# A change to a kernel

A Trainium2 kernel in raw Bass. Each change is traced through the code before it is run; then its result is given, and at the end why.

## The inputs

From the reference program:

~~~python
kernel_name = 'mk_hybrid_d1_jaxref_r8_364c13'
~~~

The reference program's inputs, by name, type and shape:

~~~text
L0_attn_a_x: float32 [4, 512, 512]
L0_attn_a_w1: float32 [512, 512]
L0_attn_a_w2: float32 [512, 512]
L0_attn_a_b2: float32 [512]
L0_attn_a_sparse_mask: float32 [512, 512]
L0_attn_b_Wqkv: float32 [512, 384]
L0_attn_b_bqkv: float32 [384]
L0_attn_b_Wo: float32 [128, 512]
L0_attn_b_bo: float32 [512]
L0_ffn_weight: float32 [512, 512]
L0_ffn_bias: float32 [512]
L0_ffn_centroids: float32 [64, 512]
L0_ffn_assignments: int32 [512]
~~~

## The kernel

This version passes the check below. Parts that the changes do not touch are left out, as marked.

~~~python
from contextlib import ExitStack
import concourse.bass as bass
from concourse import mybir
F32 = mybir.dt.float32
F32R = mybir.dt.float32r
I32 = mybir.dt.int32
ALU = mybir.AluOpType
ACT = mybir.ActivationFunctionType
AX = mybir.AxisListType
P = 128
NB, S, D = 4, 512, 512
TPB = S // P
NT = NB * TPB
KC = D // P
DH = D // 4
NC = 64
EPS = 1e-5
THRESHOLD = 0.01
INV_TEMPERATURE = 10.0
SCALE = float(DH) ** -0.5
T_BANKS = 4
M_BANKS = 4
FREED_BY_VECTOR = ("attn", "q", "k", "pv", "wo")
def schedule():
    o = []
    def step(*s):
        o.append(s)
    def transposed(what, b, t):
        step("T", what, b, t)
        step("lo", what, b, t)
    def residual(what, stage, b, t):
        step(what, "", b, t)
        step("stats", stage, b, t)
        step("norm", stage, b, t)
    for c in range(KC):
        step("T", "w2", 0, c)
        step("w1", "", 0, c)
        step("lo", "w2", 0, c)
    for t in range(TPB):
        step("stats", 1, 0, t)
        step("norm", 1, 0, t)
        step("M", "attn", 0, t)
        if t:
            step("split_attn", "", 0, t - 1)
            transposed("x1", 0, t - 1)
        step("mask_attn", "", 0, t)
    step("biases", "", 0, 0)
    transposed("x1", 0, TPB - 1)
    step("split_attn", "", 0, TPB - 1)
    for t in range(TPB):
        step("stats", 1, 1, t)
        step("norm", 1, 1, t)
        step("T", "ffn", 0, t)
        step("M", "y1", 0, t)
        step("lo", "ffn", 0, t)
        if t:
            transposed("x1", 1, t - 1)
            residual("x1", 2, 0, t - 1)
    transposed("cen", 0, 0)
    transposed("x1", 1, TPB - 1)
    for b in range(1, NB):
        for t in range(TPB):
            ahead = t + (b > 1)
            if ahead < TPB:
                step("T", "x2", b - 1, ahead)
            step("M", "y1", b, t)
            if t:
                residual("x1", 2, b, t - 1)
            elif b == 1:
                residual("x1", 2, 0, TPB - 1)
            if ahead < TPB:
                step("lo", "x2", b - 1, ahead)
            if b + 1 < NB:
                step("stats", 1, b + 1, t)
                step("norm", 1, b + 1, t)
        step("M", "cl2", b - 1, 0)
        residual("x1", 2, b, TPB - 1)
        if b + 1 < NB:
            for t in range(TPB):
                step("T", "x1", b + 1, t)
                if t == TPB - 1:
                    step("T", "x2", b, 0)
                step("M", "dn2", b - 1, t)
                step("lo", "x1", b + 1, t)
                if t == TPB - 1:
                    step("lo", "x2", b, 0)
                if t == 0:
                    step("T", "tc2", b - 1, 0)
                    step("logit2", "", b - 1, 0)
                if t == 2:
                    step("prob2", "", b - 1, 0)
    clustered(step, transposed, 2, "x3")
    for t in range(TPB):
        residual("x2", 3, 0, t)
        transposed("x3", 0, t)
    for b in range(NB):
        step("M", "q", b, 0)
        if b:
            transposed("x4", b - 1, 0)
        step("M", "k", b, 0)
        step("lo_q", "", b, 0)
        if b:
            transposed("x4", b - 1, 1)
        step("M", "v", b, 0)
        step("lo_k", "", b, 0)
        if b:
            transposed("x4", b - 1, 2)
            transposed("x4", b - 1, 3)
        for t in range(TPB):
            step("M", "sc", b, t)
            step("exp", "", b, t)
            if t == 1:
                transposed("v", b, 0)
        if b:
            step("M", "cl4", b - 1, 0)
        for t in range(TPB):
            step("T", "p", b, t)
            if b and (b < NB - 1 or t < 1) and t < TPB - 1:
                step("M", "dn4", b - 1, t)
            step("lo", "p", b, t)
            if b and t == 1:
                step("T", "tc4", b - 1, 0)
                step("logit4", "", b - 1, 0)
            if b and t == 2:
                step("prob4", "", b - 1, 0)
            if b + 1 < NB:
                residual("x2", 3, b + 1, t)
                if t:
                    transposed("x3", b + 1, t - 1)
        step("M", "pv", b, 0)
        if b + 1 < NB:
            step("T", "x3", b + 1, TPB - 1)
            if b:
                step("M", "dn4", b - 1, TPB - 1)
            step("lo", "x3", b + 1, TPB - 1)
        step("lo_o", "", b, 0)
        for t in range(TPB):
            step("M", "wo", b, t)
        for t in range(TPB):
            residual("x3", 4, b, t)
    clustered(step, transposed, 4, None)
    for n in range(NT):
        step("out", "", *divmod(n if n < NT - 2 * TPB else NT - 3 * TPB + n if n < NT - TPB else n - TPB, TPB))
    return o
def clustered(step, transposed, stage, following):
    b, what = NB - 1, f"x{stage}"
    dense, clusters = f"dn{stage}", f"cl{stage}"
    if stage == 4:
        step("M", dense, b - 1, 1)
    for t in range(TPB):
        if stage == 2 and t < 2:
            step("M", dense, b - 1, t)
        transposed(what, b, t)
        if stage == 2 and t == 1:
            step("T", "tc2", b - 1, 0)
            step("logit2", "", b - 1, 0)
            step("prob2", "", b - 1, 0)
    step("M", clusters, b, 0)
    step("M", dense, b, 0)
    step("T", f"tc{stage}", b, 0)
    step(f"logit{stage}", "", b, 0)
    step("M", dense, b, 1)
    step(f"prob{stage}", "", b, 0)
    step("M", dense, b, 2)
    step(f"best{stage}", "", 0, 0)
    step("M", dense, b, 3)
    step(f"mask{stage}", "", 0, 0)
    step("M", dense, b - 1, 2)
    step("M", dense, b - 1, 3)
def masked_by_vector(kind, _, b, t):
    return b * TPB + t < TPB and t % 2 == 0 if kind == "x2" else t % TPB == 2
def program(nc, x_d, w1_d, w2_d, b2_d, sparse_d, wqkv_d, bqkv_d, wo_d, bo_d, ffn_d, fb_d, cen_d,
            assign_d, out_d):
    STEPS = schedule()
    T_AT = {}
    M_AT = {}
# ... lines 177 to 181 left out
        if s[0] in ("mask2", "mask4"):
            M_AT[s[0], 0, 0] = len(M_AT)
        if s[0] == "M":
            M_AT[s[1:]] = len(M_AT)
    M_JOBS = list(M_AT)
    STAT_AT = {s[1:]: n for n, s in enumerate([s for s in STEPS if s[0] == "stats"])}
    MASK_AT = {s: n for n, s in enumerate([s for s in STEPS if s[0] in ("x2", "out") and not masked_by_vector(*s)])}
    NORM_AT = {s[1:]: n for n, s in enumerate([s for s in STEPS if s[0] == "norm"])}
    HI_JOBS = [j for j in T_AT if j[0] not in ("tc2", "tc4", "best2", "best4")]
    HI_AT = {j: n for n, j in enumerate(HI_JOBS)}
    SOFT = [(s[0][-1], s[2]) for s in STEPS if s[0] in ("logit2", "logit4")]
    assert list(T_AT.values()) == [T_AT[j] for j in [
        (s[1:] if s[0] == "lo" else ("tc" + s[0][-1], s[2], 0) if s[0] in ("logit2", "logit4") else (s[0], 0, 0))
        for s in STEPS if s[0] in ("lo", "logit2", "logit4", "best2", "best4")]]
    ctx = ExitStack()
    with ctx:
        def sb(name, shape, dt=F32):
            return ctx.enter_context(nc.sbuf_tensor(name, shape, dt))
        def sem(name):
            return ctx.enter_context(nc.semaphore(name))
# ... lines 202 to 212 left out
        w1_hi, w1_lo = even_hi, even_lo
        w2t_hi = sb("w2t_hi", [P, KC, D], F32R)
        w2t_lo = sb("w2t_lo", [P, KC, D], F32R)
# ... lines 216 to 246 left out
        onehot = sb("onehot", [P, D], F32R)
# ... lines 248 to 254 left out
        bias1 = sb("bias1", [P, D], F32R)
        bias2 = sb("bias2", [P, D], F32R)
        bias_raw = y_tok[0:33, 0:2, :]
# ... lines 258 to 273 left out
        t_bank = [ctx.enter_context(nc.psum_tensor(f"t_bank{i}", [P, 512], F32)) for i in range(T_BANKS)]
        m_bank = [ctx.enter_context(nc.psum_tensor(f"m_bank{i}", [P, 512], F32)) for i in range(M_BANKS)]
        ld = {k: sem("ld_" + k) for k in ("w2", "w1", "sparse", "x0", "x1", "x2", "x3", "ffn", "cen",
                                          "wqkv", "wo", "small", "bias")}
        consts = sem("consts")
# ... lines 279 to 285 left out
        stats_done = sem("stats_done")
# ... lines 287 to 289 left out
        w1_split = sem("w1_split")
        attn_hi_done = sem("attn_hi_done")
        attn_split = sem("attn_split")
        bias_split = sem("bias_split")
        late_split = sem("late_split")
        x1_done = sem("x1_done")
        x2_done = sem("x2_done")
        out_done = sem("out_done")
        bo_added = sem("bo_added")
        y_masked = sem("y_masked")
# ... lines 300 to 304 left out
        onehot_done = sem("onehot_done")
        chain = sem("chain")
        pchain = sem("pchain")
        stored = sem("stored")
        def m_freed(m):
            dve = M_JOBS[m][0] in FREED_BY_VECTOR
            n = sum((j[0] in FREED_BY_VECTOR) == dve for j in M_JOBS[:m + 1])
            return (m_dve if dve else m_act), n
        def feat(tensor, t):
            return tensor[:, :, t * P:(t + 1) * P]
        def clustered_in(b):
            return (odd_hi, odd_lo) if b == NB - 1 else (even_hi, even_lo)
        def f32(ap):
            return ap.bitcast(F32)
# ... lines 319 to 333 left out
        def bank_view(what, bank):
            if what == "cen":
                return bank[:, 0:KC * NC].rearrange("p (k c) -> p k c", k=KC)
            if what in ("w2", "ffn", "v"):
                return bank[:, :]
            return bank[:, :].rearrange("p (k c) -> p k c", k=KC)
        block = ctx.enter_context(nc.Block())
        @block.sync
        def _(sp):
            rows_of = lambda d: d.rearrange("(c p) n -> p c n", p=P)
            def load_x(b):
                sp.dma_start(x_tok[:, b * TPB:(b + 1) * TPB, :], rows_of(x_d[b])).then_inc(ld[f"x{b}"], 16)
            sp.dma_start(w2_raw[:, :, :], rows_of(w2_d)).then_inc(ld["w2"], 16)
            sp.dma_start(w1_raw[:, :, :], rows_of(w1_d)).then_inc(ld["w1"], 16)
            load_x(0)
            sp.dma_start(sparse, rows_of(sparse_d)).then_inc(ld["sparse"], 16)
            sp.dma_start(cen_raw, cen_d).then_inc(ld["cen"], 16)
            sp.wait_ge(t_done, T_AT["w2", 0, KC - 1] + 1)
            sp.dma_start(ffn_raw[:, :, :], rows_of(ffn_d)).then_inc(ld["ffn"], 16)
            load_x(1)
            sp.wait_ge(attn_split, KC)
            sp.dma_start(wo_raw, wo_d).then_inc(ld["wo"], 16)
            sp.dma_start(wqkv_raw, rows_of(wqkv_d)).then_inc(ld["wqkv"], 16)
            load_x(2)
            load_x(3)
            outs = [b * TPB + t for kind, _, b, t in STEPS if kind == "out"]
            for at, n in enumerate(outs):
                sp.wait_ge(out_done, at + 1)
                sp.dma_start(out_d[n // TPB, (n % TPB) * P:(n % TPB + 1) * P, :], x_tok[:, n, :]).then_inc(stored, 16)
            sp.wait_ge(stored, 16 * NT)
        @block.gpsimd
        def _(pool):
            pchained = [0]
            def link(ins):
                pchained[0] += 1
                ins.then_inc(pchain, 1)
                pool.wait_ge(pchain, pchained[0])
            pool.memset(ident[:, :], 0.0).then_inc(pchain, 1)
            pchained[0] += 1
            pool.wait_ge(pchain, 1)
            pool.affine_select(out=ident[:, :], in_=ident[:, :], compare_op=ALU.not_equal, fill=1.0,
                               base=0, pattern=[[-1, P]], channel_multiplier=1).then_inc(consts, 1)
            pool.memset(half[:, :], -0.5).then_inc(consts, 1)
            pool.memset(f32(ones[:, :]), 1.0).then_inc(consts, 1)
            pool.memset(f32(bias1[:, :]), 0.0).then_inc(consts, 1)
            pool.memset(f32(bias2[:, :]), 0.0).then_inc(consts, 1)
            pool.memset(f32(csel[:, :]), 0.0).then_inc(consts, 1)
            pool.memset(best[:, :, :], 0.0).then_inc(consts, 1)
            pool.iota(cluster[:, :], pattern=[[0, 1]], base=0, channel_multiplier=1,
                      allow_small_or_imprecise_dtypes=True).then_inc(consts, 1)
            pieces = [("hi", c) for c in range(KC + 1)] + [("lo", c) for c in range(KC + 1)]
            def split_late(part, c):
                if (part, c) == ("hi", 0):
                    pool.wait_ge(ld["wqkv"], 16)
                    pool.wait_ge(ld["wo"], 16)
                if (part, c) == ("lo", 0):
                    pool.wait_ge(late_split, KC + 1)
                raw = wo_raw if c == KC else wqkv_raw[:, c, :]
                hi = wo_hi[:, :] if c == KC else wqkv_hi[:, c, :]
                lo = wo_lo[:, :] if c == KC else wqkv_lo[:, c, :]
                if part == "hi":
                    pool.tensor_copy(hi, raw).then_inc(late_split, 1)
                else:
                    pool.tensor_tensor(lo, raw, f32(hi), ALU.subtract).then_inc(late_split, 1)
            for kind, what, b, t in STEPS:
                n = b * TPB + t
                if kind == "stats":
                    at = STAT_AT[what, b, t]
                    i = (what - 1) * NT + n
                    pool.wait_ge(stats_done, at + 1)
                    link(pool.tensor_scalar(ve[:, i:i + 1], mv[:, i, 1:2], EPS, None, ALU.add))
                    link(pool.tensor_tensor(rstd[:, i:i + 1], ve[:, i:i + 1], half[:, :], ALU.pow))
                    pool.tensor_scalar(nbias[:, i:i + 1], mv[:, i, 0:1], rstd[:, i:i + 1], -1.0, ALU.mult,
                                       ALU.mult).then_inc(rstd_done, 1)
                    if (what == 2 and b >= 1 or what == 1 and b >= 2) and pieces:
                        split_late(*pieces.pop(0))
                elif (kind, what, b, t) in MASK_AT:
                    last = "mask2" if kind == "x2" else "mask4"
                    pool.wait_ge(*m_freed(M_AT[last, 0, 0]))
                    pool.wait_ge(*m_freed(M_AT["dn2" if kind == "x2" else "dn4", b, t]))
                    pool.tensor_tensor(y_tok[:, n, :], y_tok[:, n, :], rows[:, :], ALU.mult).then_inc(y_masked, 1)
                elif kind == "norm" and what == 3:
                    pool.wait_ge(norm_done, NORM_AT[3, b, t] + 1)
                    if n == 0:
                        pool.wait_ge(ld["bias"], 16)
                    pool.tensor_tensor(x_tok[:, n, :], x_tok[:, n, :], bo[:, :], ALU.add).then_inc(bo_added, 1)
        @block.scalar
        def _(act):
            act.dma_start(bias_raw[0:1, 0, :], b2_d.rearrange("(a n) -> a n", a=1)).then_inc(ld["small"], 16)
            act.dma_start(bias_raw[32:33, 0, :], b2_d.rearrange("(a n) -> a n", a=1)).then_inc(ld["small"], 16)
            act.dma_start(bias_raw[0:1, 1, :], fb_d.rearrange("(a n) -> a n", a=1)).then_inc(ld["small"], 16)
            act.dma_start(bias_raw[32:33, 1, :], fb_d.rearrange("(a n) -> a n", a=1)).then_inc(ld["small"], 16)
            act.dma_start(bqkv[:, :], bqkv_d.rearrange("(j p) -> p j", p=P),
                          allow_slow_non_contiguous=True).then_inc(ld["small"], 16)
            act.dma_start(assign, assign_d.rearrange("(a n) -> a n", a=1).broadcast_to([P, D])).then_inc(ld["small"], 16)
            act.dma_start(bo[:, :], bo_d.rearrange("(a n) -> a n", a=1).broadcast_to([P, D])).then_inc(ld["bias"], 16)
            for kind, what, b, t in STEPS:
                n = b * TPB + t
                if kind == "w1":
                    if t == 0:
                        act.wait_ge(ld["w1"], 16)
                    act.activation(w1_hi[:, t, :], w1_raw[:, t, :], ACT.Copy).then_inc(w1_hi_done, 1)
                elif kind == "norm":
                    i = (what - 1) * NT + n
# ... lines 438 to 441 left out
                    elif what >= 3:
                        act.wait_ge(t_done, T_AT[f"x{what - 2}", NB - 1, t] + 1)
                    act.activation(dst[:, t, :], x_tok[:, n, :], ACT.Identity, bias=nbias[:, i:i + 1],
                                   scale=rstd[:, i:i + 1]).then_inc(norm_done, 1)
# ... lines 446 to 468 left out
                elif kind == "M" and what != "attn" and what != "wo":
# ... lines 470 to 492 left out
                    elif what in ("q", "k"):
# ... lines 494 to 496 left out
                        if b == 0 and what == "q":
                            act.wait_ge(ld["small"], 96)
                        act.activation((q_hi, k_hi)[j], bank[:, :], ACT.Identity,
                                       bias=bqkv[:, j:j + 1]).then_inc(m_hi, 1)
                    elif what == "v":
                        if b:
                            act.wait_ge(t_done, T_AT["v", b - 1, 0] + 1)
                        else:
                            act.wait_ge(late_split, 2 * KC + 2)
                        act.activation(vt[:, :], bank[:, :], ACT.Identity, bias=bqkv[:, 2:3]).then_inc(m_act, 1)
                    elif what == "pv":
                        if b:
# ... lines 509 to 519 left out
                    act.activation(ce[:, :, :], cl[:, :, :], ACT.Exp, scale=INV_TEMPERATURE).then_inc(c_exp, 1)
                elif kind in ("mask2", "mask4"):
                    m = M_AT[kind, 0, 0]
                    act.wait_ge(m_done, m + 1)
                    if kind == "mask4":
                        act.wait_ge(y_masked, sum(s[0] == "x2" for s in MASK_AT))
                    act.activation(rows[:, :], m_bank[m % M_BANKS][:, :], ACT.Copy).then_inc(m_act, 1)
        @block.vector
        def _(dve):
            chained = [0]
            def link(ins):
                chained[0] += 1
                ins.then_inc(chain, 1)
                dve.wait_ge(chain, chained[0])
            for kind, what, b, t in STEPS:
                n = b * TPB + t
                if kind == "lo":
                    j = T_AT[what, b, t]
                    hi, lo = split_of(what, b, t)
                    dve.wait_ge(t_hi, HI_AT[what, b, t] + 1)
                    dve.tensor_tensor(lo, bank_view(what, t_bank[j % T_BANKS]), f32(hi), ALU.subtract).then_inc(t_free, 1)
                elif kind == "stats":
                    i = (what - 1) * NT + n
                    at = STAT_AT[what, b, t]
                    if what == 1:
                        dve.wait_ge(ld[f"x{b}"], 16)
                    elif what == 4:
                        dve.wait_ge(*m_freed(M_AT["wo", b, t]))
                    else:
                        dve.wait_ge((x1_done, x2_done)[what - 2], n + 1)
                    link(dve.bn_stats(st[:, at % 2, :], x_tok[:, n, :]))
                    dve.bn_aggr(mv[:, i, :], st[:, at % 2, :]).then_inc(stats_done, 1)
                elif kind == "w1":
                    dve.wait_ge(w1_hi_done, t + 1)
                    dve.tensor_tensor(w1_lo[:, t, :], w1_raw[:, t, :], f32(w1_hi[:, t, :]),
                                      ALU.subtract).then_inc(w1_split, 1)
                elif kind == "mask_attn":
                    m = M_AT["attn", 0, t]
                    if t == 0:
                        dve.wait_ge(ld["sparse"], 16)
                    dve.wait_ge(m_done, m + 1)
                    dve.tensor_tensor(attn_f[:, t, :], m_bank[m % M_BANKS][:, :], sparse[:, t, :],
                                      ALU.mult).then_inc(m_dve, 1)
                elif kind == "split_attn":
                    dve.wait_ge(attn_hi_done, t + 1)
                    dve.tensor_tensor(attn_lo[:, t, :], attn_f[:, t, :], f32(attn_hi[:, t, :]),
                                      ALU.subtract).then_inc(attn_split, 1)
                elif kind == "biases":
                    dve.wait_ge(ld["small"], 96)
                    dve.wait_ge(consts, 8)
                    for j, bias in enumerate((bias1, bias2)):
                        link(dve.tensor_copy(bias[0:1, :], bias_raw[0:1, j, :]))
                        link(dve.tensor_copy(bias[32:33, :], bias_raw[32:33, j, :]))
                        link(dve.tensor_tensor(bias[32:33, :], bias_raw[32:33, j, :], f32(bias[32:33, :]),
                                               ALU.subtract))
                    dve.tensor_scalar(onehot[:, :], assign, cluster[:, 0:1], None, ALU.is_equal)\
                       .then_inc(bias_split, 1)
                elif kind == "x1":
                    dve.wait_ge(*m_freed(M_AT["y1", b, t]))
                    dve.tensor_tensor(x_tok[:, n, :], x_tok[:, n, :], gelu[:, n % 2, :], ALU.add).then_inc(x1_done, 1)
                elif kind in ("x2", "out"):
                    late = kind == "out"
                    if masked_by_vector(kind, what, b, t):
                        dve.wait_ge(*m_freed(M_AT["mask4" if late else "mask2", 0, 0]))
                        dve.wait_ge(*m_freed(M_AT["dn4" if late else "dn2", b, t]))
                        link(dve.tensor_tensor(y_tok[:, n, :], y_tok[:, n, :], rows[:, :], ALU.mult))
                    else:
                        dve.wait_ge(y_masked, MASK_AT[kind, what, b, t] + 1)
                    dve.scalar_tensor_tensor(out=x_tok[:, n, :], in0=y_tok[:, n, :], scalar=qsel[:, int(late), n:n + 1],
                                             in1=x_tok[:, n, :], op0=ALU.mult, op1=ALU.add)\
                       .then_inc(out_done if late else x2_done, 1)
                elif kind in ("lo_q", "lo_k"):
                    c = ("lo_q", "lo_k").index(kind)
                    m = M_AT["qk"[c], b, 0]
                    hi, lo = ((q_hi, q_lo), (k_hi, k_lo))[c]
                    dve.wait_ge(m_hi, 3 * b + c + 1)
                    dve.scalar_tensor_tensor(out=lo, in0=m_bank[m % M_BANKS][:, :], scalar=bqkv[:, c:c + 1],
                                             in1=f32(hi), op0=ALU.add, op1=ALU.subtract).then_inc(m_dve, 1)
                elif kind == "lo_o":
                    m = M_AT["pv", b, 0]
                    dve.wait_ge(m_hi, 3 * b + 3)
                    dve.tensor_tensor(o_lo, m_bank[m % M_BANKS][:, :], f32(o_hi), ALU.subtract).then_inc(m_dve, 1)
                elif kind == "exp":
                    m = M_AT["sc", b, t]
                    dve.wait_ge(m_done, m + 1)
                    link(dve.tensor_reduce(out=mx[:, n:n + 1], in_=m_bank[m % M_BANKS][:, :], op=ALU.max, axis=AX.X))
                    dve.tensor_scalar(nmx[:, n:n + 1], mx[:, n:n + 1], -SCALE, None, ALU.mult).then_inc(max_done, 1)
                elif kind == "x3":
                    m = M_AT["wo", b, t]
                    dve.wait_ge(*m_freed(M_AT["sc", b, t]))
                    link(dve.reciprocal(rden[:, n:n + 1], den[:, n:n + 1]))
                    dve.wait_ge(m_done, m + 1)
                    dve.wait_ge(bo_added, n + 1)
                    dve.scalar_tensor_tensor(out=x_tok[:, n, :], in0=m_bank[m % M_BANKS][:, :],
                                             scalar=rden[:, n:n + 1], in1=x_tok[:, n, :],
                                             op0=ALU.mult, op1=ALU.add).then_inc(m_dve, 1)
                elif kind in ("logit2", "logit4"):
                    tc = T_AT["tc" + kind[-1], b, 0]
                    at = SOFT.index((kind[-1], b))
# ... lines 619 to 625 left out
                    dve.tensor_tensor(cl[:, :, :], cl[:, :, :], cmx[:, :].unsqueeze(2).broadcast_to([P, TPB, NC]),
                                      ALU.subtract).then_inc(c_shift, 1)
                elif kind in ("prob2", "prob4"):
                    at = SOFT.index((kind[-1], b))
# ... lines 630 to 648 left out
                    dve.wait_ge(t_free, tm + 1)
                    dve.tensor_scalar(csel[0:NC, :], csel1[:, :].broadcast_to([NC, P]), THRESHOLD, None,
                                      ALU.is_gt).then_inc(csel_done, 1)
        @block.tensor
        def _(pe):
            pe.wait_ge(consts, 8)
            def products(bank, pairs, bias=None):
                count = 3 * len(pairs) + (bias is not None)
                n = 0
                for (a_hi, a_lo), (w_hi, w_lo) in pairs:
                    for a, w in ((a_hi, w_hi), (a_lo, w_hi), (a_hi, w_lo)):
                        ins = pe.matmul(bank[:, :], a, w, start=(n == 0), stop=(n == count - 1))
                        n += 1
                if bias is not None:
                    ins = pe.matmul(bank[:, :], ones[:, :], bias[:, :], start=False, stop=True)
                return ins
            def t_free_for(j):
                if j >= T_BANKS:
                    pe.wait_ge(t_free, j - T_BANKS + 1)
                return t_bank[j % T_BANKS]
            def m_free_for(m):
                if m >= M_BANKS:
                    pe.wait_ge(*m_freed(m - M_BANKS))
                return m_bank[m % M_BANKS]
            def split_ready(what, b, t):
                pe.wait_ge(t_free, T_AT[what, b, t] + 1)
            for kind, what, b, t in STEPS:
                n = b * TPB + t
                if kind == "T":
                    j = T_AT[what, b, t]
                    bank = t_free_for(j)
                    if what in ("x1", "x2", "x3", "x4"):
                        stage = int(what[1])
                        src = (xn_odd, xn_even)[(stage - 1) % 2][:, t, :]
                        pe.wait_ge(norm_done, NORM_AT[stage, b, t] + 1)
                        blocks = [src[:, c * P:(c + 1) * P] for c in range(KC)]
                    elif what in ("w2", "ffn"):
                        raw = w2_raw if what == "w2" else ffn_raw
                        if t == 0:
                            pe.wait_ge(ld[what], 16)
                        blocks = [raw[:, c, t * P:(t + 1) * P] for c in range(KC)]
                    elif what == "cen":
                        pe.wait_ge(ld["cen"], 16)
                        blocks = [cen_raw[:, c * P:(c + 1) * P] for c in range(KC)]
                    elif what == "v":
                        pe.wait_ge(*m_freed(M_AT["v", b, 0]))
                        blocks = [vt[:, c * P:(c + 1) * P] for c in range(KC)]
                    elif what == "p":
                        pe.wait_ge(*m_freed(M_AT["sc", b, t]))
                        blocks = [p_tok[:, t, c * P:(c + 1) * P] for c in range(KC)]
                    else:
                        pe.wait_ge(*m_freed(M_AT["cl" + what[-1], b, 0]))
                        blocks = [lg[:, c * P:(c + 1) * P] for c in range(TPB)]
                    for c, blk in enumerate(blocks):
                        r = blk.shape[0]
                        ins = pe.transpose(bank[:, c * r:(c + 1) * r], blk, ident[0:r, 0:r])
                    ins.then_inc(t_done, 1)
                elif kind == "M":
                    m = M_AT[what, b, t]
                    bank = m_free_for(m)
                    cols = slice(t * P, (t + 1) * P)
                    if what == "attn":
                        if t == 0:
                            pe.wait_ge(w1_split, KC)
                            split_ready("w2", 0, KC - 1)
                        ins = products(bank, [((w1_hi[:, c, cols], w1_lo[:, c, cols]),
                                               (w2t_hi[:, c, :], w2t_lo[:, c, :])) for c in range(KC)])
                    elif what == "y1":
                        if b == 0 and t == 0:
                            pe.wait_ge(attn_split, KC)
                            pe.wait_ge(bias_split, 1)
                        split_ready("x1", b, t)
                        ins = products(bank, [((odd_hi[:, c, cols], odd_lo[:, c, cols]),
                                               (attn_hi[:, c, :], attn_lo[:, c, :])) for c in range(KC)], bias1)
                    elif what in ("cl2", "cl4"):
                        if what == "cl2" and b == 0:
                            split_ready("cen", 0, 0)
# ... lines 726 to 736 left out
                    elif what in ("q", "k", "v"):
                        w = slice("qkv".index(what) * DH, ("qkv".index(what) + 1) * DH)
                        if b == 0 and what == "q":
                            pe.wait_ge(late_split, 2 * KC + 2)
                        if what == "q":
                            split_ready("x3", b, TPB - 1)
                        ins = products(bank, [((wqkv_hi[:, c, w], wqkv_lo[:, c, w]),
                                               (odd_hi[:, c, :], odd_lo[:, c, :])) for c in range(KC)])
                    elif what == "sc":
                        if t == 0:
                            pe.wait_ge(*m_freed(M_AT["k", b, 0]))
                        ins = products(bank, [((q_hi[:, cols], q_lo[:, cols]), (k_hi, k_lo))])
                    elif what == "pv":
# ... lines 750 to 753 left out
                    elif what == "wo":
                        if t == 0:
                            pe.wait_ge(*m_freed(M_AT["pv", b, 0]))
                        ins = products(bank, [((o_hi[:, cols], o_lo[:, cols]), (wo_hi[:, :], wo_lo[:, :]))])
                    ins.then_inc(m_done, 1)
                elif kind in ("best2", "best4"):
                    j = T_AT[kind, 0, 0]
                    bank = t_free_for(j)
                    pe.wait_ge(best_done, 1 + (kind == "best4"))
                    pe.transpose(bank[0:NC, 0:P], best1[:, :], ident[:, :]).then_inc(t_done, 1)
                elif kind in ("mask2", "mask4"):
                    m = M_AT[kind, 0, 0]
                    bank = m_free_for(m)
                    pe.wait_ge(csel_done, 1 + (kind == "mask4"))
                    pe.matmul(bank[:, :], csel[:, :], onehot[:, :], start=True, stop=True).then_inc(m_done, 1)
_INS = ["L0_attn_a_x", "L0_attn_a_w1", "L0_attn_a_w2", "L0_attn_a_b2", "L0_attn_a_sparse_mask", "L0_attn_b_Wqkv",
        "L0_attn_b_bqkv", "L0_attn_b_Wo", "L0_attn_b_bo", "L0_ffn_weight", "L0_ffn_bias", "L0_ffn_centroids",
        "L0_ffn_assignments"]
def kernel(**inputs):
    import numpy as np
    import concourse.bacc as bacc
# ... lines 775 to 777 left out
    for name in _INS:
        a = np.ascontiguousarray(inputs[name])
        arrays[f"in_{name}"] = a
        args.append(nc.dram_tensor(f"in_{name}", a.shape, mybir.dt.from_np(a.dtype), kind="ExternalInput").ap())
    out = nc.dram_tensor("out", (NB, S, D), F32, kind="ExternalOutput").ap()
# ... lines 783 to 786 left out
~~~

## The check

Each version is built for the chip and then run in the instruction-level simulator with its race detector on. The run must end, and the outputs must be finite and agree with the reference within bounds. A version can fail by a data race, a semaphore race, a deadlock, NaN or inf, wrong values, a read of memory that it has not written, or a refusal by the build. The simulator fills memory that was never written with NaN and refuses most reads of bytes that still belong to an earlier tile. The race detector takes semaphore waits and drains, with what follows from them, as order. Queue order serves between TensorE's matmuls and transposes, except in the row-tile case below; on another engine it does not order a compute instruction's write after an earlier compute instruction's read, whatever the distance. It also counts as data races, when nothing orders them, two engines on one PSUM bank and 32-partition quadrant, reads included; two matmuls from different row tiles of one tiling mode into one bank and quadrant; and two Pool instructions in which different Q7 cores both read or both write the same 16 partitions, the cores being counted from each operand's start partition. A wait on an engine's compute instruction covers its earlier compute instructions. Most reads of SBUF or PSUM bytes last written under another tensor's name are refused, padding included.

## Change 1, to the kernel above

~~~diff
--- before.py
+++ after.py
@@ -31,56 +31,79 @@
     def residual(what, stage, b, t):
         step(what, "", b, t)
         step("stats", stage, b, t)
-        step("norm", stage, b, t)
     for c in range(KC):
         step("T", "w2", 0, c)
         step("w1", "", 0, c)
         step("lo", "w2", 0, c)
     for t in range(TPB):
-        step("stats", 1, 0, t)
-        step("norm", 1, 0, t)
         step("M", "attn", 0, t)
+        step("mask_attn", "", 0, t)
         if t:
             step("split_attn", "", 0, t - 1)
-            transposed("x1", 0, t - 1)
-        step("mask_attn", "", 0, t)
-    step("biases", "", 0, 0)
-    transposed("x1", 0, TPB - 1)
+            step("norm", 1, 0, t - 1)
+        step("stats", 1, 0, t)
+    step("T", "x1", 0, 0)
     step("split_attn", "", 0, TPB - 1)
+    step("norm", 1, 0, TPB - 1)
+    step("lo", "x1", 0, 0)
+    for t in range(1, TPB):
+        transposed("x1", 0, t)
+    step("onehot", "", 0, 0)
     for t in range(TPB):
+        step("T", "ffn", 0, t)
+        if t >= 2:
+            step("T", "x1", 1, t - 2)
+        step("M", "y1", 0, t)
+        if t:
+            residual("x1", 2, 0, t - 1)
+        step("lo", "ffn", 0, t)
+        if t >= 2:
+            step("lo", "x1", 1, t - 2)
         step("stats", 1, 1, t)
-        step("norm", 1, 1, t)
-        step("T", "ffn", 0, t)
-        step("M", "y1", 0, t)
-        step("lo", "ffn", 0, t)
         if t:
-            transposed("x1", 1, t - 1)
-            residual("x1", 2, 0, t - 1)
+            step("norm", 1, 1, t - 1)
+            if t >= 2:
+                step("norm", 2, 0, t - 2)
     transposed("cen", 0, 0)
-    transposed("x1", 1, TPB - 1)
     for b in range(1, NB):
         for t in range(TPB):
-            ahead = t + (b > 1)
-            if ahead < TPB:
-                step("T", "x2", b - 1, ahead)
+            jobs = []
+            if b == 1 and t < 2:
+                jobs.append(("x1", 1, t + 2))
+            if b == 1 or t + 1 < TPB:
+                jobs.append(("x2", b - 1, t + (b > 1)))
+            for job in jobs:
+                step("T", *job)
             step("M", "y1", b, t)
             if t:
                 residual("x1", 2, b, t - 1)
             elif b == 1:
                 residual("x1", 2, 0, TPB - 1)
-            if ahead < TPB:
-                step("lo", "x2", b - 1, ahead)
+            for job in jobs:
+                step("lo", *job)
+            if b == 1 and t == 0:
+                step("norm", 1, 1, TPB - 1)
+                step("norm", 2, 0, TPB - 2)
+            elif b == 1 and t == 1:
+                step("norm", 2, 0, TPB - 1)
+            elif t >= 2:
+                step("norm", 2, b, t - 2)
             if b + 1 < NB:
                 step("stats", 1, b + 1, t)
-                step("norm", 1, b + 1, t)
+                if t:
+                    step("norm", 1, b + 1, t - 1)
         step("M", "cl2", b - 1, 0)
         residual("x1", 2, b, TPB - 1)
+        step("norm", 2, b, TPB - 2)
         if b + 1 < NB:
+            step("norm", 1, b + 1, TPB - 1)
             for t in range(TPB):
                 step("T", "x1", b + 1, t)
                 if t == TPB - 1:
                     step("T", "x2", b, 0)
                 step("M", "dn2", b - 1, t)
+                if t == 0:
+                    step("norm", 2, b, TPB - 1)
                 step("lo", "x1", b + 1, t)
                 if t == TPB - 1:
                     step("lo", "x2", b, 0)
@@ -89,20 +112,36 @@
                     step("logit2", "", b - 1, 0)
                 if t == 2:
                     step("prob2", "", b - 1, 0)
-    clustered(step, transposed, 2, "x3")
+    clustered(step, transposed, 2)
+    for t in range(TPB):
+        step("masked", "x2", 0, t)
     for t in range(TPB):
         residual("x2", 3, 0, t)
-        transposed("x3", 0, t)
+        if t:
+            step("norm", 3, 0, t - 1)
+            transposed("x3", 0, t - 1)
+    step("norm", 3, 0, TPB - 1)
+    transposed("x3", 0, TPB - 1)
     for b in range(NB):
         step("M", "q", b, 0)
         if b:
+            residual("x3", 4, b - 1, TPB - 1)
+            step("norm", 4, b - 1, TPB - 2)
             transposed("x4", b - 1, 0)
         step("M", "k", b, 0)
         step("lo_q", "", b, 0)
         if b:
+            step("norm", 4, b - 1, TPB - 1)
             transposed("x4", b - 1, 1)
         step("M", "v", b, 0)
         step("lo_k", "", b, 0)
+        if b + 1 < NB:
+            for t in range(TPB):
+                step("bias_o", "", b, t)
+                step("masked", "x2", b + 1, t)
+        else:
+            for t in range(TPB):
+                step("bias_o", "", b, t)
         if b:
             transposed("x4", b - 1, 2)
             transposed("x4", b - 1, 3)
@@ -113,47 +152,66 @@
                 transposed("v", b, 0)
         if b:
             step("M", "cl4", b - 1, 0)
+        if b + 1 < NB:
+            residual("x2", 3, b + 1, 0)
         for t in range(TPB):
             step("T", "p", b, t)
+            if b + 1 < NB and t >= 2:
+                step("T", "x3", b + 1, t - 2)
             if b and (b < NB - 1 or t < 1) and t < TPB - 1:
                 step("M", "dn4", b - 1, t)
             step("lo", "p", b, t)
-            if b and t == 1:
+            if b + 1 < NB:
+                if t >= 2:
+                    step("lo", "x3", b + 1, t - 2)
+                step("norm", 3, b + 1, t)
+                if t + 1 < TPB:
+                    residual("x2", 3, b + 1, t + 1)
+            if b and t == 0:
                 step("T", "tc4", b - 1, 0)
+            if b and t == 0:
                 step("logit4", "", b - 1, 0)
             if b and t == 2:
                 step("prob4", "", b - 1, 0)
-            if b + 1 < NB:
-                residual("x2", 3, b + 1, t)
-                if t:
-                    transposed("x3", b + 1, t - 1)
         step("M", "pv", b, 0)
         if b + 1 < NB:
-            step("T", "x3", b + 1, TPB - 1)
+            step("T", "x3", b + 1, TPB - 2)
             if b:
                 step("M", "dn4", b - 1, TPB - 1)
-            step("lo", "x3", b + 1, TPB - 1)
+            step("lo", "x3", b + 1, TPB - 2)
         step("lo_o", "", b, 0)
+        if b + 1 < NB:
+            step("T", "x3", b + 1, TPB - 1)
         for t in range(TPB):
             step("M", "wo", b, t)
-        for t in range(TPB):
+        if b + 1 < NB:
+            step("lo", "x3", b + 1, TPB - 1)
+        for t in range(TPB - 1):
             residual("x3", 4, b, t)
-    clustered(step, transposed, 4, None)
-    for n in range(NT):
-        step("out", "", *divmod(n if n < NT - 2 * TPB else NT - 3 * TPB + n if n < NT - TPB else n - TPB, TPB))
+            if t:
+                step("norm", 4, b, t - 1)
+    step("M", "dn4", NB - 2, 1)
+    residual("x3", 4, NB - 1, TPB - 1)
+    step("norm", 4, NB - 1, TPB - 2)
+    clustered(step, transposed, 4)
+    outs = [divmod(n if n < NT - 2 * TPB else n + TPB if n < NT - TPB else n - TPB, TPB) for n in range(NT)]
+    for out in outs:
+        step("masked", "out", *out)
+        step("out", "", *out)
     return o
-def clustered(step, transposed, stage, following):
+def clustered(step, transposed, stage):
     b, what = NB - 1, f"x{stage}"
     dense, clusters = f"dn{stage}", f"cl{stage}"
-    if stage == 4:
-        step("M", dense, b - 1, 1)
     for t in range(TPB):
-        if stage == 2 and t < 2:
+        if t < 2 and stage == 2:
             step("M", dense, b - 1, t)
+        if t == 0:
+            step("norm", stage, b, TPB - 1)
         transposed(what, b, t)
-        if stage == 2 and t == 1:
+        if stage == 2 and t == 0:
             step("T", "tc2", b - 1, 0)
             step("logit2", "", b - 1, 0)
+        if stage == 2 and t == 1:
             step("prob2", "", b - 1, 0)
     step("M", clusters, b, 0)
     step("M", dense, b, 0)
@@ -167,7 +225,7 @@
     step(f"mask{stage}", "", 0, 0)
     step("M", dense, b - 1, 2)
     step("M", dense, b - 1, 3)
-def masked_by_vector(kind, _, b, t):
+def masked_by_vector(kind, b, t):
     return b * TPB + t < TPB and t % 2 == 0 if kind == "x2" else t % TPB == 2
 def program(nc, x_d, w1_d, w2_d, b2_d, sparse_d, wqkv_d, bqkv_d, wo_d, bo_d, ffn_d, fb_d, cen_d,
             assign_d, out_d):
@@ -185,7 +243,8 @@
             M_AT[s[1:]] = len(M_AT)
     M_JOBS = list(M_AT)
     STAT_AT = {s[1:]: n for n, s in enumerate([s for s in STEPS if s[0] == "stats"])}
-    MASK_AT = {s: n for n, s in enumerate([s for s in STEPS if s[0] in ("x2", "out") and not masked_by_vector(*s)])}
+    MASK_AT = {s[1:]: n for n, s in enumerate([s for s in STEPS if s[0] == "masked" and not masked_by_vector(*s[1:])])}
+    BIAS_AT = {s[2:]: n for n, s in enumerate([s for s in STEPS if s[0] == "bias_o"])}
     NORM_AT = {s[1:]: n for n, s in enumerate([s for s in STEPS if s[0] == "norm"])}
     HI_JOBS = [j for j in T_AT if j[0] not in ("tc2", "tc4", "best2", "best4")]
     HI_AT = {j: n for n, j in enumerate(HI_JOBS)}
@@ -381,6 +440,14 @@
             pool.memset(best[:, :, :], 0.0).then_inc(consts, 1)
             pool.iota(cluster[:, :], pattern=[[0, 1]], base=0, channel_multiplier=1,
                       allow_small_or_imprecise_dtypes=True).then_inc(consts, 1)
+            pool.wait_ge(ld["small"], 96)
+            pool.wait_ge(consts, 8)
+            for j, bias in enumerate((bias1, bias2)):
+                link(pool.tensor_copy(bias[32:33, :], bias_raw[32:33, j, :]))
+                link(pool.tensor_copy(bias[0:1, :], bias_raw[0:1, j, :]))
+                pool.tensor_tensor(bias[32:33, :], bias_raw[32:33, j, :], f32(bias[32:33, :]),
+                                   ALU.subtract).then_inc(bias_split, 1)
+                pool.wait_ge(bias_split, j + 1)
             pieces = [("hi", c) for c in range(KC + 1)] + [("lo", c) for c in range(KC + 1)]
             def split_late(part, c):
                 if (part, c) == ("hi", 0):
@@ -407,12 +474,12 @@
                                        ALU.mult).then_inc(rstd_done, 1)
                     if (what == 2 and b >= 1 or what == 1 and b >= 2) and pieces:
                         split_late(*pieces.pop(0))
-                elif (kind, what, b, t) in MASK_AT:
-                    last = "mask2" if kind == "x2" else "mask4"
+                elif kind == "masked" and (what, b, t) in MASK_AT:
+                    last = "mask2" if what == "x2" else "mask4"
                     pool.wait_ge(*m_freed(M_AT[last, 0, 0]))
-                    pool.wait_ge(*m_freed(M_AT["dn2" if kind == "x2" else "dn4", b, t]))
+                    pool.wait_ge(*m_freed(M_AT["dn2" if what == "x2" else "dn4", b, t]))
                     pool.tensor_tensor(y_tok[:, n, :], y_tok[:, n, :], rows[:, :], ALU.mult).then_inc(y_masked, 1)
-                elif kind == "norm" and what == 3:
+                elif kind == "bias_o":
                     pool.wait_ge(norm_done, NORM_AT[3, b, t] + 1)
                     if n == 0:
                         pool.wait_ge(ld["bias"], 16)
@@ -523,6 +590,7 @@
                     act.wait_ge(m_done, m + 1)
                     if kind == "mask4":
                         act.wait_ge(y_masked, sum(s[0] == "x2" for s in MASK_AT))
+                        act.wait_ge(x2_done, NT)
                     act.activation(rows[:, :], m_bank[m % M_BANKS][:, :], ACT.Copy).then_inc(m_act, 1)
         @block.vector
         def _(dve):
@@ -564,27 +632,22 @@
                     dve.wait_ge(attn_hi_done, t + 1)
                     dve.tensor_tensor(attn_lo[:, t, :], attn_f[:, t, :], f32(attn_hi[:, t, :]),
                                       ALU.subtract).then_inc(attn_split, 1)
-                elif kind == "biases":
+                elif kind == "onehot":
+                    dve.wait_ge(consts, 8)
                     dve.wait_ge(ld["small"], 96)
-                    dve.wait_ge(consts, 8)
-                    for j, bias in enumerate((bias1, bias2)):
-                        link(dve.tensor_copy(bias[0:1, :], bias_raw[0:1, j, :]))
-                        link(dve.tensor_copy(bias[32:33, :], bias_raw[32:33, j, :]))
-                        link(dve.tensor_tensor(bias[32:33, :], bias_raw[32:33, j, :], f32(bias[32:33, :]),
-                                               ALU.subtract))
                     dve.tensor_scalar(onehot[:, :], assign, cluster[:, 0:1], None, ALU.is_equal)\
-                       .then_inc(bias_split, 1)
+                       .then_inc(onehot_done, 1)
                 elif kind == "x1":
                     dve.wait_ge(*m_freed(M_AT["y1", b, t]))
                     dve.tensor_tensor(x_tok[:, n, :], x_tok[:, n, :], gelu[:, n % 2, :], ALU.add).then_inc(x1_done, 1)
                 elif kind in ("x2", "out"):
                     late = kind == "out"
-                    if masked_by_vector(kind, what, b, t):
+                    if masked_by_vector(kind, b, t):
                         dve.wait_ge(*m_freed(M_AT["mask4" if late else "mask2", 0, 0]))
                         dve.wait_ge(*m_freed(M_AT["dn4" if late else "dn2", b, t]))
                         link(dve.tensor_tensor(y_tok[:, n, :], y_tok[:, n, :], rows[:, :], ALU.mult))
                     else:
-                        dve.wait_ge(y_masked, MASK_AT[kind, what, b, t] + 1)
+                        dve.wait_ge(y_masked, MASK_AT[kind, b, t] + 1)
                     dve.scalar_tensor_tensor(out=x_tok[:, n, :], in0=y_tok[:, n, :], scalar=qsel[:, int(late), n:n + 1],
                                              in1=x_tok[:, n, :], op0=ALU.mult, op1=ALU.add)\
                        .then_inc(out_done if late else x2_done, 1)
@@ -609,7 +672,7 @@
                     dve.wait_ge(*m_freed(M_AT["sc", b, t]))
                     link(dve.reciprocal(rden[:, n:n + 1], den[:, n:n + 1]))
                     dve.wait_ge(m_done, m + 1)
-                    dve.wait_ge(bo_added, n + 1)
+                    dve.wait_ge(bo_added, BIAS_AT[b, t] + 1)
                     dve.scalar_tensor_tensor(out=x_tok[:, n, :], in0=m_bank[m % M_BANKS][:, :],
                                              scalar=rden[:, n:n + 1], in1=x_tok[:, n, :],
                                              op0=ALU.mult, op1=ALU.add).then_inc(m_dve, 1)
@@ -652,12 +715,12 @@
         @block.tensor
         def _(pe):
             pe.wait_ge(consts, 8)
-            def products(bank, pairs, bias=None):
+            def products(bank, pairs, bias=None, first=True, last=True):
                 count = 3 * len(pairs) + (bias is not None)
                 n = 0
                 for (a_hi, a_lo), (w_hi, w_lo) in pairs:
                     for a, w in ((a_hi, w_hi), (a_lo, w_hi), (a_hi, w_lo)):
-                        ins = pe.matmul(bank[:, :], a, w, start=(n == 0), stop=(n == count - 1))
+                        ins = pe.matmul(bank[:, :], a, w, start=(first and n == 0), stop=(last and n == count - 1))
                         n += 1
                 if bias is not None:
                     ins = pe.matmul(bank[:, :], ones[:, :], bias[:, :], start=False, stop=True)
@@ -708,15 +771,16 @@
                     bank = m_free_for(m)
                     cols = slice(t * P, (t + 1) * P)
                     if what == "attn":
-                        if t == 0:
-                            pe.wait_ge(w1_split, KC)
-                            split_ready("w2", 0, KC - 1)
-                        ins = products(bank, [((w1_hi[:, c, cols], w1_lo[:, c, cols]),
-                                               (w2t_hi[:, c, :], w2t_lo[:, c, :])) for c in range(KC)])
+                        for c in range(KC):
+                            if t == 0:
+                                pe.wait_ge(w1_split, c + 1)
+                                split_ready("w2", 0, c)
+                            ins = products(bank, [((w1_hi[:, c, cols], w1_lo[:, c, cols]),
+                                                   (w2t_hi[:, c, :], w2t_lo[:, c, :]))], first=c == 0, last=c == KC - 1)
                     elif what == "y1":
                         if b == 0 and t == 0:
                             pe.wait_ge(attn_split, KC)
-                            pe.wait_ge(bias_split, 1)
+                            pe.wait_ge(bias_split, 2)
                         split_ready("x1", b, t)
                         ins = products(bank, [((odd_hi[:, c, cols], odd_lo[:, c, cols]),
                                                (attn_hi[:, c, :], attn_lo[:, c, :])) for c in range(KC)], bias1)
@@ -765,6 +829,7 @@
                     m = M_AT[kind, 0, 0]
                     bank = m_free_for(m)
                     pe.wait_ge(csel_done, 1 + (kind == "mask4"))
+                    pe.wait_ge(onehot_done, 1)
                     pe.matmul(bank[:, :], csel[:, :], onehot[:, :], start=True, stop=True).then_inc(m_done, 1)
 _INS = ["L0_attn_a_x", "L0_attn_a_w1", "L0_attn_a_w2", "L0_attn_a_b2", "L0_attn_a_sparse_mask", "L0_attn_b_Wqkv",
         "L0_attn_b_bqkv", "L0_attn_b_Wo", "L0_attn_b_bo", "L0_ffn_weight", "L0_ffn_bias", "L0_ffn_centroids",
~~~

### Trace

1. The hunks in order.
 - schedule(): norms are separated from residual() and lag the stats; "biases" becomes "onehot", now after split_attn 3; T/lo pairs for x1 and x3, and the T of tc4, move; "masked" and "bias_o" steps are added; x3(b,3) moves past M q.
 - clustered(): its last norm goes inside, and logit2 and prob2 shift.
 - masked_by_vector, MASK_AT and BIAS_AT get new keys.
 - Pool: bias1 and bias2 are split from bias_raw, using pchain and bias_split.
 - Pool: masked multiplies and bo additions run on their own steps.
 - ACT: mask4 adds x2_done >= 16.
 - DVE: onehot increments onehot_done; keys change for y_masked and bo_added.
 - PE: attn waits per chunk with first/last flags; y1 waits bias_split >= 2; the mask matmul waits onehot_done.

2. Assert on T order against lo order. First loop, t=2: T ffn2, T x1(1,0), then lo ffn2, lo x1(1,0). Middle, b=1 t=0: T x1(1,2), T x2(0,0), then the lo steps alike. For b=2, x2(1,1..3) come at t=0..2, while x2(1,0) came in the block before. In the p loop at t=2: T p2, T x3(b+1,0), lo p2, lo x3(b+1,0). After pv, x3(b+1,2) is closed before T x3(b+1,3). tc4 stands after lo p0 and is followed by logit4. The orders match, and at most two jobs are open against four banks.

3. Does PE wait for a norm whose step comes later? T x1(1,0) at t=2 needs norm(1,1,0), issued at t=1. T x1(1,3) at b=1 t=1 needs norm(1,1,3) at b=1 t=0. T x2(0,3) at b=1 t=3 needs norm(2,0,3), issued at b=1 t=1. T x3(b+1,0) at p t=2 needs the norm issued at p t=0, whose x2 and stats precede the loop. T x4(b-1,3) follows norm(4,b-1,3), which comes after M k. In clustered, the last norm precedes transposed t=0. Each producer lies earlier.

4. Is an xn slot overwritten early? Partly left out: kernel, the b>0 waits in norm. By schedule, norm(2,1,0) at b=1 t=2 follows T x2(0,0) at t=0; norm(2,1,3) follows T x2(0,3); norm(1,2,3) follows T x1(1,3); norm(2,3,3) follows T x2(2,3). A per-tile t_done wait can therefore be met without a cycle. The printed stage 3/4 wait names x1 or x2 of b=3, already transposed.

5. M banks with x3(b,3) moved. M order is wo0, wo1, wo2, wo3, q, k, v, sc0. Slot reuse: q needs wo0, k wo1, v wo2, sc0 wo3. x3(b,3) runs on DVE after M q and before lo_q, so m_dve still counts wo3, q, k in M order. At the end, dn4(2,1) needs wo0, freed by x3(3,0). No cycle, no wrong count.

6. Pool bias split. `pool.wait_ge(consts, 8)`: increments are affine_select, half, ones, bias1, bias2, csel, best, iota = 8. Different cores write partition 32 here (memset from start 0, copy from start 32), and the Trainium skill (GPSIMD reference) says program order does not order the Q7 cores. The consts wait orders the memsets. Each copy is linked through pchain before the subtraction reads bias[32:33]; the subtraction is waited with `pool.wait_ge(bias_split, j + 1)`. pchained began at 1, matching the first memset. Source and destination are SBUF, legal on Pool, and small is 6 DMAs x 16 = 96.

7. Who uses those rows? PE y1(0,0) waits bias_split >= 2, which follows both rows of bias1 and bias2. bias_raw is y_tok slots 0 and 1; dn2(0,0) writes slot 0 only after PE work that follows y1(0,0), so Pool's reads come first. The old DVE waits went with the old writes.

8. Could the onehot move expose assign? Formerly it preceded split_attn 3 and thus SP's wo and wqkv loads after `attn_split` 4; now onehot does not precede that signal. Where assign, wo_raw and wqkv_raw lie is left out: kernel. An overlay with them, or with gelu (first written at y1(0,0)), would race. No printed line shows one. If assign sits in later y_tok slots, dn2 follows DVE residual steps that come after onehot, since norm 2 needs stats 2; that ordering would hold. onehot itself is read by PE behind `pe.wait_ge(onehot_done, 1)`, and onehot_done is a declared semaphore.

9. Attn products. Each call has one pair, count 3. start is true only at c=0 n=0 and stop only at c=3 n=2, so 12 matmuls form one group. The Trainium skill (PSUM page) has one first_mm per group, kept here. At t=0, chunk c waits w1_split >= c+1 and t_free >= c+1. DVE reaches both after waiting for the ACT hi halves, so the hi halves are ordered too. For t>0 the waits already passed.

10. y_masked counts. Vector masks x2 at n=0 and 2, and out at t=2. MASK_AT then has 14 x2 keys, with `s[0] == "x2"` matching the new key. The keys ("x2", b, t) fit both Pool's lookup and DVE's. masked x2(b+1) runs after M v(b) and before its residual; all dn2 and mask2 jobs are done by the end of clustered(2). Rows overwritten at mask4: Pool's reads by y_masked 14, DVE's own n=0 and 2 reads by the added x2_done 16. Last trips: outs are 0..7, 12..15, 8..11 as before, and each masked step precedes its out.

11. bias_o. Pool adds bo after `norm_done` for NORM_AT[3,b,t] + 1, so ACT's read of x_tok is over; that norm depended on the DVE write through stats_done and rstd_done. For b=0 all four norm 3 steps precede M q. For b+1 they lie in the p loop of b. DVE x3 waits BIAS_AT + 1, equal to n+1, in order. Pool does not block ahead: its waits in bias_o and masked all name earlier steps.

12. Gelu slots and splits. y1(1,0), n=4, reuses slot 0, last read by x1 n=2, a step in the first loop at t=3. x1(1,0) hi replaces odd columns 0 at t=2, after M y1(0,0). The ACT wait itself is left out: kernel; a per-tile wait fits, as the old schedule also interleaved these. split_of is left out too, but its arguments keep their meaning.

13. Soft buffers. logit2(2), prob2(2), then logit2(3); logit4(b-1) at t=0, prob4(b-1) at t=2, before the next. SOFT stays in order, and cl2/cl4 is freed before each tc.

14. Weighing: counters, order and bank reuse all close. The riskiest new access is Pool's bias split in partition 32, closed by consts 8, the pchain links and bias_split. What remains is the unseen placement of assign beside the late loads, which would be a data race. The forecast is a pass.

Verdict before the run: it passes the check (chance of passing: 78 in 100).

### Result

The version passed the check.

## Why change 1 passed

A near version failed with a data race:

~~~text
RaceCondition: Serialization hazard (Pool instruction with Q7 core 0 reading SBUF partitions 32-47 then Pool instruction with Q7 core 2 reading SBUF partitions 32-47): the earlier instruction is Pool instruction #20 and engine Pool is only synchronized with Pool instructions through #18 when the current instruction issues; two Q7 cores both reading, or both writing, the same 16 SBUF partitions at the same time can corrupt data and hang the Pool engine (seen on trn2 hardware). Make the Pool engine wait for the earlier instruction's completion before it issues the current one.
Earlier instruction:
[cut]
~~~

From that version to this one:

~~~diff
--- before.py
+++ after.py
@@ -445,7 +445,8 @@
             for j, bias in enumerate((bias1, bias2)):
                 link(pool.tensor_copy(bias[32:33, :], bias_raw[32:33, j, :]))
-                pool.tensor_copy(bias[0:1, :], bias_raw[0:1, j, :]).then_inc(bias_split, 1)
+                link(pool.tensor_copy(bias[0:1, :], bias_raw[0:1, j, :]))
                 pool.tensor_tensor(bias[32:33, :], bias_raw[32:33, j, :], f32(bias[32:33, :]),
                                    ALU.subtract).then_inc(bias_split, 1)
+                pool.wait_ge(bias_split, j + 1)
             pieces = [("hi", c) for c in range(KC + 1)] + [("lo", c) for c in range(KC + 1)]
             def split_late(part, c):
@@ -780,5 +781,5 @@
                         if b == 0 and t == 0:
                             pe.wait_ge(attn_split, KC)
-                            pe.wait_ge(bias_split, 4)
+                            pe.wait_ge(bias_split, 2)
                         split_ready("x1", b, t)
                         ins = products(bank, [((odd_hi[:, c, cols], odd_lo[:, c, cols]),
~~~

The weakest place is the seam between Pool's new bias split and the Pool work after it. `f32(bias[32:33, :])` starts at partition 32, so Q7 core 0 reads partitions 32-47. The next Pool compute in program order is likely the first stats `pool.tensor_scalar(ve[:, i:i + 1], mv[:, i, 1:2], ...)`. It starts at partition 0, so core 2 reads 32-47.

The near version's last completion wait on Pool was the link after the j=1 copy of row 32. Behind it came the unlinked row-0 copy and the subtraction. That fits the message's "synchronized ... through #18" and earlier instruction #20, likely that subtraction; the message names neither line. Waiting on `stats_done` orders DVE's work, not Pool's own.

Here `pool.wait_ge(bias_split, j + 1)` waits for each subtraction before Pool goes on. Both copies are linked, so only the two subtractions raise `bias_split`, and PE's `pe.wait_ge(bias_split, 2)` covers both rows of both biases. At the front, `pool.wait_ge(consts, 8)` separates the full-height memsets from the row-32 copies.

The deciding rule, two Q7 cores both reading the same 16 partitions, comes from the message. The Trainium skill's GPSIMD reference adds that consecutive Pool instructions are no barrier between cores.

The trace in hindsight. The forecast was right. Two side remarks were wrong and did not bear on the result. Step 1 says that prob2 shifts in clustered(), but only the T of tc2 and logit2 move to t = 0, and prob2 stays at t = 1. Step 7 says that the old DVE waits went with the old writes, but the `onehot` branch keeps both `dve.wait_ge(consts, 8)` and `dve.wait_ge(ld["small"], 96)`, and only the links went. Step 6 decided it: it quotes the `consts` wait, the links and `pool.wait_ge(bias_split, j + 1)`, and step 14 names this as the riskiest place. It looked at cores writing partition 32 and at what the subtraction reads. It did not name the read against read between the last subtraction and the next full-height Pool instruction, which is what the wait prevents. Steps 4, 8 and 12 rested on left-out lines: the norm waits for b > 0, the placement of `assign`, the ACT waits on gelu and `split_of`. The result settles those doubts for the checker; none was run on a chip.

To carry over. When small operands starting at partition 32 move to Pool, check that the last of them is waited for before the next Pool instruction starting at partition 0, even where both only read the shared 16 partitions.
